# A change to a kernel

A Trainium2 kernel in raw Bass. Each change is traced through the code before it is run; then its result is given, and at the end why.

## The kernel

This version passes the check below.

~~~python
import concourse.bass as bass
from concourse import mybir
from contextlib import ExitStack
def dlrm_tower(nc, ids, dense, tables, ident, w1, b1, w2, b2, w3, out):
    fp32 = mybir.dt.float32
    i32 = mybir.dt.int32
    ALU = mybir.AluOpType
    ACT = mybir.ActivationFunctionType
    P = 128
    TILES = ids.shape[0]
    NT = len(tables)
    NF = NT + 1
    D = dense.shape[2]
    NJ = NF - 1
    HALF_K = 16
    SB = 2 * P
    STEP = 4
    TURNS = TILES // STEP
    N1, N2 = w1.shape[1], w2.shape[1]
    C1, C2 = N1 // P, N2 // P
    PIECES, FILL = pair_pieces(NF)
    ZC = len(FILL)
    GROUPS = (NF + 3) // 4
    PER_TURN = STEP * GROUPS // 2
    GATHERED = 16 * NT
    MOVED = 16 * len(PIECES)
    ctx = ExitStack()
    with ctx:
        def sb(name, shape, dt=fp32):
            return ctx.enter_context(nc.sbuf_tensor(name, shape, dt))
        def sem(name):
            return ctx.enter_context(nc.semaphore(name))
        idx = [sb(f"idx{q}", [P, NT], i32) for q in range(STEP)]
        rows = [sb(f"rows{q}", [P, NF, D]) for q in range(STEP)]
        feats = [sb(f"feats{q}", [D, P, NF]) for q in range(STEP)]
        denseT = [sb(f"denseT{u}", [D, 4, 2, 32]) for u in range(2)]
        gram = [sb(f"gram{u}", [NJ, NJ, SB]) for u in range(2)]
        pairs = [sb(f"pairs{u}", [P, ZC, SB]) for u in range(2)]
        h1 = sb("h1", [P, C1, SB])
        h2 = sb("h2", [P, C2, SB])
        y = sb("y", [1, TILES * P])
        ident_sb = sb("ident_sb", [P, P])
        w1_sb = sb("w1_sb", [P, ZC + 1, N1])
        w2_sb = sb("w2_sb", [P, C1, N2])
        w3_sb = sb("w3_sb", [P, C2])
        b1_sb = sb("b1_sb", [P, C1])
        b2_sb = sb("b2_sb", [P, C2])
        psum = ctx.enter_context(nc.psum_tensor("psum", [P, 8, 512], fp32))
        TP, GP, HP = (0, 1), (2, 3), (4, 5)
        idx_in = [sem(f"idx_in{q}") for q in range(STEP)]
        dense_in = [sem(f"dense_in{q}") for q in range(STEP)]
        gathered = [sem(f"gathered{q}") for q in range(STEP)]
        ident_in = sem("ident_in")
        weights_in = sem("weights_in")
        transposed = [sem(f"transposed{b}") for b in range(2)]
        feats_out = [sem(f"feats_out{b}") for b in range(2)]
        gram_done = [sem(f"gram_done{h}") for h in range(2)]
        gram_out = [sem(f"gram_out{h}") for h in range(2)]
        pairs_in = [sem(f"pairs_in{u}") for u in range(2)]
        mlp_a = sem("mlp_a")
        mlp_b = sem("mlp_b")
        relu_act = sem("relu_act")
        relu_dve = sem("relu_dve")
        y_out = sem("y_out")
        stored = sem("stored")
        tile_begun = sem("tile_begun")
        block = ctx.enter_context(nc.Block())
        def group_bank(q, g):
            return (GROUPS * q + g) % 2
        def groups_upto(q, g, b):
            n = GROUPS * q + g + 1
            return (n + 1) // 2 if b == 0 else n // 2
        @block.sync
        def _(sp):
            def load_tile(i, q, first):
                if not first:
                    sp.wait_ge(gathered[q], GATHERED * i)
                sp.dma_start(idx[q][:, :], ids[4 * i + q, :, :]).then_inc(idx_in[q], 16)
                if not first:
                    b = group_bank(q, GROUPS - 1)
                    sp.wait_ge(transposed[b], PER_TURN * (i - 1) + groups_upto(q, GROUPS - 1, b))
                sp.dma_start(rows[q][:, 0, :], dense[4 * i + q, :, :]).then_inc(dense_in[q], 16)
            def move_pairs(s, u):
                for h in range(2):
                    sp.wait_ge(gram_out[h], 8 * (s + 1))
                for c, p0, n, j0, w in PIECES:
                    sp.dma_start(pairs[u][p0:p0 + n * w, c, :],
                                 gram[u][0:n, j0 - 1:j0 - 1 + w, :]).then_inc(pairs_in[u], 16)
            load_tile(0, 0, True)
            sp.dma_start(ident_sb[:, :], ident).then_inc(ident_in, 16)
            for q in range(1, STEP):
                load_tile(0, q, True)
            sp.dma_start(w1_sb[:, :, :], w1.rearrange("(c p) n -> p c n", p=P)).then_inc(weights_in, 16)
            sp.dma_start(w2_sb[:, :, :], w2.rearrange("(c p) n -> p c n", p=P)).then_inc(weights_in, 16)
            sp.dma_start(w3_sb[:, :], w3).then_inc(weights_in, 16)
            sp.dma_start(b1_sb[:, :], b1).then_inc(weights_in, 16)
            sp.dma_start(b2_sb[:, :], b2).then_inc(weights_in, 16)
            def turn(i, first):
                for u in range(2):
                    if not first:
                        for q in (2 * u, 2 * u + 1):
                            load_tile(i, q, False)
                    if not (first and u == 0):
                        s = 2 * i + u - 1
                        move_pairs(s, 1 - u)
            turn(0, True)
            with sp.Fori(1, TURNS) as i:
                turn(i, False)
            move_pairs(2 * TURNS - 1, 1)
            sp.wait_ge(y_out, 2 * TURNS)
            sp.dma_start(out, y[:, :]).then_inc(stored, 16)
            sp.wait_ge(stored, 16)
        @block.gpsimd
        def _(pool):
            def turn(i, first):
                for q in range(STEP):
                    pool.wait_ge(idx_in[q], 16 * (i + 1))
                    if not first:
                        b = group_bank(q, GROUPS - 1)
                        pool.wait_ge(transposed[b], PER_TURN * (i - 1) + groups_upto(q, GROUPS - 1, b))
                    pool.sem_inc(tile_begun, 1)
                    for f in range(NT):
                        pool.indirect_dma_start(
                            out=rows[q][:, f + 1, :], out_offset=None, in_=tables[f],
                            in_offset=bass.IndirectOffsetOnAxis(ap=idx[q][:, f:f + 1], axis=0),
                        ).then_inc(gathered[q], 16)
            turn(0, True)
            with pool.Fori(1, TURNS) as i:
                turn(i, False)
        def copy_feats(eng, copy, b, q, i, first):
            u, t = q // 2, q % 2
            if not first:
                eng.wait_ge(gram_done[1], 4 * i + q - 3)
            for g in range(GROUPS):
                if group_bank(q, g) != b:
                    continue
                w = min(4, NF - 4 * g)
                eng.wait_ge(transposed[b], PER_TURN * i + groups_upto(q, g, b))
                if g == 0:
                    if not first:
                        eng.wait_ge(mlp_b, 2 * (2 * i + u - 2) + 1)
                    copy(denseT[u][:, :, t, :],
                         psum[:, TP[b], 0:P].rearrange("d (s k) -> d s k", s=4))
                copy(feats[q][:, :, 4 * g:4 * g + w],
                     psum[:, TP[b], 0:w * P].rearrange("d (f n) -> d n f", f=w)).then_inc(feats_out[b], 1)
        def copy_gram(eng, copy, h, q, i, first):
            u, t = q // 2, q % 2
            eng.wait_ge(gram_done[h], 4 * i + q + 1)
            if t == 0 and not first:
                eng.wait_ge(pairs_in[u], MOVED * i)
            dst = gram[u][:, :, :].rearrange("i j (s t h k) -> i j s t h k", s=4, t=2, h=2)
            for s in range(4):
                copy(dst[:, :, s, t, h, :],
                     psum[32 * s:32 * s + NJ, GP[h], 0:HALF_K * NJ].rearrange("i (k j) -> i j k", j=NJ),
                     ).then_inc(gram_out[h], 1)
        @block.scalar
        def _(act):
            def copy(o, x):
                return nc.scalar.activation(o, x, ACT.Copy)
            def relu_layer1(s):
                act.wait_ge(mlp_a, 2 * s + 1)
                for c in range(2):
                    nc.scalar.activation(h1[:, c, :], psum[:, HP[0], c * SB:(c + 1) * SB], ACT.Relu,
                                         bias=b1_sb[:, c:c + 1]).then_inc(relu_act, 1)
            def relu_layer2(s):
                act.wait_ge(mlp_a, 2 * s + 2)
                for c in range(C2):
                    nc.scalar.activation(h2[:, c, :], psum[:, HP[0], c * SB:(c + 1) * SB], ACT.Relu,
                                         bias=b2_sb[:, c:c + 1]).then_inc(relu_act, 1)
            def copy_y(s):
                act.wait_ge(mlp_b, 2 * s + 2)
                copy(y[:, bass.ds(s * SB, SB)], psum[0:1, HP[1], 0:SB]).then_inc(y_out, 1)
            def turn(i, first):
                for u in range(2):
                    mlp = not (first and u == 0)
                    s = 2 * i + u - 1
                    copy_feats(act, copy, 0, 2 * u, i, first)
                    copy_feats(act, copy, 0, 2 * u + 1, i, first)
                    if mlp:
                        relu_layer1(s)
                    copy_gram(act, copy, 0, 2 * u, i, first)
                    if mlp:
                        relu_layer2(s)
                    copy_gram(act, copy, 0, 2 * u + 1, i, first)
                    if mlp:
                        copy_y(s)
            act.wait_ge(weights_in, 16 * 5)
            turn(0, True)
            with act.Fori(1, TURNS) as i:
                turn(i, False)
            relu_layer1(2 * TURNS - 1)
            relu_layer2(2 * TURNS - 1)
            copy_y(2 * TURNS - 1)
        @block.vector
        def _(dve):
            def copy(o, x):
                return nc.vector.tensor_copy(o, x)
            def relu_layer1(s):
                dve.wait_ge(mlp_b, 2 * s + 1)
                for c in range(2, C1):
                    nc.vector.tensor_scalar(h1[:, c, :], psum[:, HP[1], (c - 2) * SB:(c - 1) * SB],
                                            b1_sb[:, c:c + 1], 0.0, ALU.add, ALU.max).then_inc(relu_dve, 1)
            def turn(i, first):
                for u in range(2):
                    copy_feats(dve, copy, 1, 2 * u, i, first)
                    copy_feats(dve, copy, 1, 2 * u + 1, i, first)
                    if not (first and u == 0):
                        relu_layer1(2 * i + u - 1)
                    copy_gram(dve, copy, 1, 2 * u, i, first)
                    copy_gram(dve, copy, 1, 2 * u + 1, i, first)
            dve.wait_ge(weights_in, 16 * 5)
            turn(0, True)
            with dve.Fori(1, TURNS) as i:
                turn(i, False)
            relu_layer1(2 * TURNS - 1)
        @block.tensor
        def _(pe):
            def transposes(i, q, first):
                pe.wait_ge(dense_in[q], 16 * (i + 1))
                pe.wait_ge(gathered[q], GATHERED * (i + 1))
                for g in range(GROUPS):
                    b = group_bank(q, g)
                    used = groups_upto(q, g, b) - 1
                    if not (first and used == 0):
                        pe.wait_ge(feats_out[b], PER_TURN * i + used)
                    for f in range(4 * g, min(4 * g + 4, NF)):
                        last = nc.tensor.transpose(psum[:, TP[b], (f - 4 * g) * P:(f - 4 * g + 1) * P],
                                                   rows[q][:, f, :], ident_sb[:, :])
                    last.then_inc(transposed[b], 1)
            def grams(i, q, first):
                for b in range(2):
                    pe.wait_ge(feats_out[b], PER_TURN * i + groups_upto(q, GROUPS - 1, b))
                for h in range(2):
                    if not (first and q == 0):
                        pe.wait_ge(gram_out[h], 4 * (4 * i + q))
                    for k in range(HALF_K):
                        for s in range(4):
                            n = 32 * s + HALF_K * h + k
                            last = nc.tensor.matmul(psum[32 * s:32 * s + NJ, GP[h], k * NJ:(k + 1) * NJ],
                                                    feats[q][:, n, 0:NJ], feats[q][:, n, 1:NF],
                                                    start=True, stop=True)
                    last.then_inc(gram_done[h], 1)
            def layer1(s, u, uses):
                pe.wait_ge(pairs_in[u], MOVED * uses)
                for half, done in ((0, mlp_a), (1, mlp_b)):
                    if not (isinstance(s, int) and s == 0):
                        pe.wait_ge(relu_act if half == 0 else y_out, 4 * s if half == 0 else s)
                    for c in (2 * half, 2 * half + 1):
                        o = psum[:, HP[half], (c % 2) * SB:(c % 2 + 1) * SB]
                        nc.tensor.matmul(o, w1_sb[:, ZC, c * P:(c + 1) * P],
                                         denseT[u][:, :, :, :].rearrange("d s t k -> d (s t k)"),
                                         start=True, stop=False)
                        for z in range(ZC):
                            last = nc.tensor.matmul(o, w1_sb[0:FILL[z], z, c * P:(c + 1) * P],
                                                    pairs[u][0:FILL[z], z, :],
                                                    start=False, stop=(z == ZC - 1))
                    last.then_inc(done, 1)
            def layer2(s):
                pe.wait_ge(relu_act, 4 * s + 2)
                pe.wait_ge(relu_dve, 2 * s + 2)
                for m in range(C2):
                    for c in range(C1):
                        last = nc.tensor.matmul(psum[:, HP[0], m * SB:(m + 1) * SB],
                                                w2_sb[:, c, m * P:(m + 1) * P], h1[:, c, :],
                                                start=(c == 0), stop=(c == C1 - 1))
                last.then_inc(mlp_a, 1)
            def layer3(s):
                pe.wait_ge(relu_act, 4 * s + 4)
                for m in range(C2):
                    last = nc.tensor.matmul(psum[0:1, HP[1], 0:SB], w3_sb[:, m:m + 1], h2[:, m, :],
                                            start=(m == 0), stop=(m == C2 - 1))
                last.then_inc(mlp_b, 1)
            def turn(i, first):
                for u in range(2):
                    mlp = not (first and u == 0)
                    s = 2 * i + u - 1
                    transposes(i, 2 * u, first)
                    transposes(i, 2 * u + 1, first)
                    if mlp:
                        layer1(s, 1 - u, i + u)
                    grams(i, 2 * u, first)
                    if mlp:
                        layer2(s)
                    grams(i, 2 * u + 1, first)
                    if mlp:
                        layer3(s)
            pe.wait_ge(ident_in, 16)
            pe.wait_ge(weights_in, 16 * 5)
            turn(0, True)
            with pe.Fori(1, TURNS) as i:
                turn(i, False)
            layer1(2 * TURNS - 1, 1, TURNS)
            layer2(2 * TURNS - 1)
            layer3(2 * TURNS - 1)
def pair_pieces(nf):
    sizes, top = [], nf - 1
    while top > 0:
        w = min(3, top)
        sizes.append((top, top - w + 1, w))
        top -= w
    fill, pieces = [], []
    for n, j0, w in sizes:
        c = next((c for c, x in enumerate(fill) if x + n * w <= 128), None)
        if c is None:
            c = len(fill)
            fill.append(0)
        pieces.append((c, fill[c], n, j0, w))
        fill[c] += n * w
    return pieces, fill
def kernel(**inputs):
    import numpy as np
    import concourse.bacc as bacc
    from concourse.bass_utils import run_bass_kernel_spmd
    ids = np.asarray(inputs["ids"])
    dense = np.asarray(inputs["r_dense_features"])
    w1 = np.asarray(inputs["W_top1"])
    batch, nt = ids.shape
    nf, d = nt + 1, dense.shape[1]
    def by_tile(a):
        return a.reshape(batch // 256, 4, 2, 32, -1).transpose(0, 2, 1, 3, 4).reshape(batch // 128, 128, -1)
    pieces, fill = pair_pieces(nf)
    rows = np.full((len(fill) + 1, 128), -1)
    row_of = {(i, j): n for n, (i, j) in enumerate(zip(*np.triu_indices(nf, 1)))}
    for c, p0, n, j0, w in pieces:
        for i in range(n):
            for jj in range(w):
                if i < j0 + jj:
                    rows[c, p0 + w * i + jj] = row_of[i, j0 + jj]
    rows[-1, :d] = len(row_of) + np.arange(d)
    padded = np.concatenate([w1, np.zeros((1, w1.shape[1]), w1.dtype)])
    arrays = {
        "ids": by_tile(ids),
        "dense": by_tile(dense),
        "ident": np.eye(128, dtype=np.float32),
        "w1": padded[rows.ravel()],
        "b1": np.asarray(inputs["b_top1"]).reshape(-1, 128).T,
        "w2": np.asarray(inputs["W_top2"]),
        "b2": np.asarray(inputs["b_top2"]).reshape(-1, 128).T,
        "w3": np.asarray(inputs["W_top3"]).reshape(-1, 128).T,
    }
    for f in range(nt):
        arrays[f"table{f}"] = np.asarray(inputs[f"tbl_{f}"])
    arrays = {k: np.ascontiguousarray(v) for k, v in arrays.items()}
    nc = bacc.Bacc("TRN2", target_bir_lowering=False, num_devices=1)
    ap = {k: nc.dram_tensor(k, v.shape, mybir.dt.from_np(v.dtype), kind="ExternalInput").ap()
          for k, v in arrays.items()}
    out = nc.dram_tensor("out", (1, batch), mybir.dt.float32, kind="ExternalOutput").ap()
    dlrm_tower(nc, ap["ids"], ap["dense"], [ap[f"table{f}"] for f in range(nt)], ap["ident"],
               ap["w1"], ap["b1"], ap["w2"], ap["b2"], ap["w3"], out)
    r = run_bass_kernel_spmd(nc, [arrays], core_ids=[0])
    return r.results[0]["out"].reshape(batch, 1)
~~~

## The check

Each version is built for the chip and then run in the instruction-level simulator with its race detector on. The run must end, and the outputs must be finite and agree with the reference within bounds. A version can fail by a data race, a semaphore race, a deadlock, NaN or inf, wrong values, a read of memory that it has not written, or a refusal by the build. The simulator fills memory that was never written with NaN and refuses most reads of bytes that still belong to an earlier tile.

## Change 1, to the kernel above

~~~diff
--- before.py
+++ after.py
@@ -1,263 +1,323 @@
 import concourse.bass as bass
 from concourse import mybir
 from contextlib import ExitStack
-def dlrm_tower(nc, ids, dense, tables, ident, w1, b1, w2, b2, w3, out):
+NUM_HOT = 8
+def dlrm_tower(nc, ids, dense, tables, ident, hot_ids, hot_tables, hot_rows, pick, w1, b1, w2, b2, w3, out):
     fp32 = mybir.dt.float32
+    fp32r = mybir.dt.float32r
+    fp16 = mybir.dt.float16
     i32 = mybir.dt.int32
     ALU = mybir.AluOpType
     ACT = mybir.ActivationFunctionType
     P = 128
-    TILES = ids.shape[0]
-    NT = len(tables)
-    NF = NT + 1
+    TURNS = ids.shape[0] // 2
+    NC = len(tables)
+    NH = len(hot_tables)
+    NR = NC + 1
+    NF = NR + NH
     D = dense.shape[2]
     NJ = NF - 1
     HALF_K = 16
     SB = 2 * P
-    STEP = 4
-    TURNS = TILES // STEP
+    HP_ROWS, HC = hot_rows.shape
+    SLOTS = 4
     N1, N2 = w1.shape[1], w2.shape[1]
     C1, C2 = N1 // P, N2 // P
     PIECES, FILL = pair_pieces(NF)
     ZC = len(FILL)
-    GROUPS = (NF + 3) // 4
-    PER_TURN = STEP * GROUPS // 2
-    GATHERED = 16 * NT
+    GROUPS = (NR + 3) // 4
+    FRONT = NH // 2 + GROUPS
+    GATHERED = 16 * NC
     MOVED = 16 * len(PIECES)
+    RELUS = C1 + C2
+    assert NH % SLOTS == 0 and C1 == 4 and C2 == 2 and NR + NH == 27
     ctx = ExitStack()
     with ctx:
         def sb(name, shape, dt=fp32):
             return ctx.enter_context(nc.sbuf_tensor(name, shape, dt))
         def sem(name):
             return ctx.enter_context(nc.semaphore(name))
-        idx = [sb(f"idx{q}", [P, NT], i32) for q in range(STEP)]
-        rows = [sb(f"rows{q}", [P, NF, D]) for q in range(STEP)]
-        feats = [sb(f"feats{q}", [D, P, NF]) for q in range(STEP)]
-        denseT = [sb(f"denseT{u}", [D, 4, 2, 32]) for u in range(2)]
-        gram = [sb(f"gram{u}", [NJ, NJ, SB]) for u in range(2)]
-        pairs = [sb(f"pairs{u}", [P, ZC, SB]) for u in range(2)]
+        idx = [sb(f"idx{t}", [P, NC], i32) for t in range(2)]
+        rows = [sb(f"rows{t}", [P, NR, D]) for t in range(2)]
+        feats = sb("feats", [D, 2, P, NF])
+        denseT = sb("denseT", [D, 4, 2, 32])
+        gram = sb("gram", [P, NJ * SB])
+        pairs = sb("pairs", [P, ZC, SB])
         h1 = sb("h1", [P, C1, SB])
         h2 = sb("h2", [P, C2, SB])
-        y = sb("y", [1, TILES * P])
+        y = sb("y", [1, TURNS * SB])
         ident_sb = sb("ident_sb", [P, P])
         w1_sb = sb("w1_sb", [P, ZC + 1, N1])
         w2_sb = sb("w2_sb", [P, C1, N2])
         w3_sb = sb("w3_sb", [P, C2])
         b1_sb = sb("b1_sb", [P, C1])
         b2_sb = sb("b2_sb", [P, C2])
+        hot_hi = sb("hot_hi", [P, NH, HC, D], fp32r)
+        hot_lo = sb("hot_lo", [P, NH, HC, D], fp32r)
+        onehot = [sb(f"onehot{n}", [P, HC, SB], fp32r) for n in range(SLOTS)]
+        hot_rows_sb = sb("hot_rows_sb", [P, HC])
+        hot_ids_sb = sb("hot_ids_sb", [NH, TURNS * SB], fp16)
+        pick_sb = sb("pick_sb", [NH, NH, P], fp16)
+        raw = [gram[0:HP_ROWS, n * HC * D:(n + 1) * HC * D] for n in range(SLOTS)]
+        raw_ids = gram[0:NH, SLOTS * HC * D:SLOTS * HC * D + TURNS * SB].bitcast(i32)
         psum = ctx.enter_context(nc.psum_tensor("psum", [P, 8, 512], fp32))
-        TP, GP, HP = (0, 1), (2, 3), (4, 5)
-        idx_in = [sem(f"idx_in{q}") for q in range(STEP)]
-        dense_in = [sem(f"dense_in{q}") for q in range(STEP)]
-        gathered = [sem(f"gathered{q}") for q in range(STEP)]
-        ident_in = sem("ident_in")
+        FP, GP, HP, IP = (0, 1), (2, 3), (4, 5), (6, 7)
+        idx_in = [sem(f"idx_in{t}") for t in range(2)]
+        dense_in = [sem(f"dense_in{t}") for t in range(2)]
+        gathered = [sem(f"gathered{t}") for t in range(2)]
+        raw_in = [sem(f"raw_in{n}") for n in range(SLOTS)]
+        ids_in = sem("ids_in")
+        consts_in = sem("consts_in")
         weights_in = sem("weights_in")
-        transposed = [sem(f"transposed{b}") for b in range(2)]
-        feats_out = [sem(f"feats_out{b}") for b in range(2)]
+        hot_split = sem("hot_split")
+        ids_cast = sem("ids_cast")
+        spread = sem("spread")
+        compared = sem("compared")
+        front = [sem(f"front{b}") for b in range(2)]
+        front_out = [sem(f"front_out{b}") for b in range(2)]
         gram_done = [sem(f"gram_done{h}") for h in range(2)]
         gram_out = [sem(f"gram_out{h}") for h in range(2)]
-        pairs_in = [sem(f"pairs_in{u}") for u in range(2)]
+        pairs_in = sem("pairs_in")
         mlp_a = sem("mlp_a")
         mlp_b = sem("mlp_b")
-        relu_act = sem("relu_act")
-        relu_dve = sem("relu_dve")
+        relu_out = sem("relu_out")
         y_out = sem("y_out")
         stored = sem("stored")
         tile_begun = sem("tile_begun")
         block = ctx.enter_context(nc.Block())
-        def group_bank(q, g):
-            return (GROUPS * q + g) % 2
-        def groups_upto(q, g, b):
-            n = GROUPS * q + g + 1
-            return (n + 1) // 2 if b == 0 else n // 2
+        def front_use(t, g):
+            n = NH + GROUPS * t + g
+            return n % 2, n // 2 + 1
+        def wait_transposed(eng, s, t):
+            b, n = front_use(t, GROUPS - 1)
+            eng.wait_ge(front[b], FRONT * s + n)
         @block.sync
         def _(sp):
-            def load_tile(i, q, first):
-                if not first:
-                    sp.wait_ge(gathered[q], GATHERED * i)
-                sp.dma_start(idx[q][:, :], ids[4 * i + q, :, :]).then_inc(idx_in[q], 16)
-                if not first:
-                    b = group_bank(q, GROUPS - 1)
-                    sp.wait_ge(transposed[b], PER_TURN * (i - 1) + groups_upto(q, GROUPS - 1, b))
-                sp.dma_start(rows[q][:, 0, :], dense[4 * i + q, :, :]).then_inc(dense_in[q], 16)
-            def move_pairs(s, u):
+            def load_tiles(s):
+                for t in range(2):
+                    sp.wait_ge(gathered[t], GATHERED * s)
+                    sp.dma_start(idx[t][:, :], ids[2 * s + t, :, :]).then_inc(idx_in[t], 16)
+                for t in range(2):
+                    wait_transposed(sp, s - 1, t)
+                    sp.dma_start(rows[t][:, 0, :], dense[2 * s + t, :, :]).then_inc(dense_in[t], 16)
+            def move_pairs(s):
                 for h in range(2):
                     sp.wait_ge(gram_out[h], 8 * (s + 1))
                 for c, p0, n, j0, w in PIECES:
-                    sp.dma_start(pairs[u][p0:p0 + n * w, c, :],
-                                 gram[u][0:n, j0 - 1:j0 - 1 + w, :]).then_inc(pairs_in[u], 16)
-            load_tile(0, 0, True)
-            sp.dma_start(ident_sb[:, :], ident).then_inc(ident_in, 16)
-            for q in range(1, STEP):
-                load_tile(0, q, True)
-            sp.dma_start(w1_sb[:, :, :], w1.rearrange("(c p) n -> p c n", p=P)).then_inc(weights_in, 16)
-            sp.dma_start(w2_sb[:, :, :], w2.rearrange("(c p) n -> p c n", p=P)).then_inc(weights_in, 16)
-            sp.dma_start(w3_sb[:, :], w3).then_inc(weights_in, 16)
-            sp.dma_start(b1_sb[:, :], b1).then_inc(weights_in, 16)
-            sp.dma_start(b2_sb[:, :], b2).then_inc(weights_in, 16)
-            def turn(i, first):
-                for u in range(2):
-                    if not first:
-                        for q in (2 * u, 2 * u + 1):
-                            load_tile(i, q, False)
-                    if not (first and u == 0):
-                        s = 2 * i + u - 1
-                        move_pairs(s, 1 - u)
-            turn(0, True)
-            with sp.Fori(1, TURNS) as i:
-                turn(i, False)
-            move_pairs(2 * TURNS - 1, 1)
-            sp.wait_ge(y_out, 2 * TURNS)
+                    sp.dma_start(pairs[p0:p0 + n * w, c, :],
+                                 gram[0:n, (j0 - 1) * SB:(j0 - 1 + w) * SB].rearrange(
+                                     "i (j b) -> i j b", j=w)).then_inc(pairs_in, 16)
+            for t in range(2):
+                sp.dma_start(idx[t][:, :], ids[t, :, :]).then_inc(idx_in[t], 16)
+            sp.dma_start(raw_ids, hot_ids).then_inc(ids_in, 16)
+            sp.dma_start(pick_sb[:, :, :], pick).then_inc(consts_in, 16)
+            sp.dma_start(hot_rows_sb[0:HP_ROWS, :], hot_rows).then_inc(consts_in, 16)
+            sp.dma_start(ident_sb[:, :], ident).then_inc(consts_in, 16)
+            for f in range(NH):
+                if f >= SLOTS:
+                    sp.wait_ge(hot_split, 2 * (f - SLOTS + 1))
+                sp.dma_start(raw[f % SLOTS], hot_tables[f].rearrange("(p c) d -> p (c d)", c=HC)
+                             ).then_inc(raw_in[f % SLOTS], 16)
+                if f == SLOTS - 1:
+                    for t in range(2):
+                        sp.dma_start(rows[t][:, 0, :], dense[t, :, :]).then_inc(dense_in[t], 16)
+                    sp.dma_start(w1_sb[:, :, :], w1.rearrange("(c p) n -> p c n", p=P)).then_inc(weights_in, 16)
+                    sp.dma_start(w2_sb[:, :, :], w2.rearrange("(c p) n -> p c n", p=P)).then_inc(weights_in, 16)
+                    sp.dma_start(w3_sb[:, :], w3).then_inc(weights_in, 16)
+                    sp.dma_start(b1_sb[:, :], b1).then_inc(weights_in, 16)
+                    sp.dma_start(b2_sb[:, :], b2).then_inc(weights_in, 16)
+            with sp.Fori(1, TURNS) as s:
+                load_tiles(s)
+                move_pairs(s - 1)
+            move_pairs(TURNS - 1)
+            sp.wait_ge(y_out, TURNS)
             sp.dma_start(out, y[:, :]).then_inc(stored, 16)
             sp.wait_ge(stored, 16)
         @block.gpsimd
         def _(pool):
-            def turn(i, first):
-                for q in range(STEP):
-                    pool.wait_ge(idx_in[q], 16 * (i + 1))
+            def turn(s, first):
+                for t in range(2):
+                    pool.wait_ge(idx_in[t], 16 * (s + 1))
                     if not first:
-                        b = group_bank(q, GROUPS - 1)
-                        pool.wait_ge(transposed[b], PER_TURN * (i - 1) + groups_upto(q, GROUPS - 1, b))
+                        wait_transposed(pool, s - 1, t)
                     pool.sem_inc(tile_begun, 1)
-                    for f in range(NT):
+                    for f in range(NC):
                         pool.indirect_dma_start(
-                            out=rows[q][:, f + 1, :], out_offset=None, in_=tables[f],
-                            in_offset=bass.IndirectOffsetOnAxis(ap=idx[q][:, f:f + 1], axis=0),
-                        ).then_inc(gathered[q], 16)
+                            out=rows[t][:, f + 1, :], out_offset=None, in_=tables[f],
+                            in_offset=bass.IndirectOffsetOnAxis(ap=idx[t][:, f:f + 1], axis=0),
+                        ).then_inc(gathered[t], 16)
             turn(0, True)
-            with pool.Fori(1, TURNS) as i:
-                turn(i, False)
-        def copy_feats(eng, copy, b, q, i, first):
-            u, t = q // 2, q % 2
-            if not first:
-                eng.wait_ge(gram_done[1], 4 * i + q - 3)
-            for g in range(GROUPS):
-                if group_bank(q, g) != b:
-                    continue
-                w = min(4, NF - 4 * g)
-                eng.wait_ge(transposed[b], PER_TURN * i + groups_upto(q, g, b))
-                if g == 0:
-                    if not first:
-                        eng.wait_ge(mlp_b, 2 * (2 * i + u - 2) + 1)
-                    copy(denseT[u][:, :, t, :],
-                         psum[:, TP[b], 0:P].rearrange("d (s k) -> d s k", s=4))
-                copy(feats[q][:, :, 4 * g:4 * g + w],
-                     psum[:, TP[b], 0:w * P].rearrange("d (f n) -> d n f", f=w)).then_inc(feats_out[b], 1)
-        def copy_gram(eng, copy, h, q, i, first):
-            u, t = q // 2, q % 2
-            eng.wait_ge(gram_done[h], 4 * i + q + 1)
-            if t == 0 and not first:
-                eng.wait_ge(pairs_in[u], MOVED * i)
-            dst = gram[u][:, :, :].rearrange("i j (s t h k) -> i j s t h k", s=4, t=2, h=2)
-            for s in range(4):
-                copy(dst[:, :, s, t, h, :],
-                     psum[32 * s:32 * s + NJ, GP[h], 0:HALF_K * NJ].rearrange("i (k j) -> i j k", j=NJ),
-                     ).then_inc(gram_out[h], 1)
+            with pool.Fori(1, TURNS) as s:
+                turn(s, False)
+        @block.vector
+        def _(dve):
+            def compare(s, f, first):
+                dve.wait_ge(spread, NH * s + f - f % 2 + 2)
+                if f >= SLOTS:
+                    dve.wait_ge(front[f % 2], FRONT * s + (f - SLOTS) // 2 + 1)
+                elif not first:
+                    dve.wait_ge(front[f % 2], FRONT * (s - 1) + (f + NH - SLOTS) // 2 + 1)
+                ids_b = psum[0:HP_ROWS, IP[f // 2 % 2], (f % 2) * SB:(f % 2 + 1) * SB]
+                nc.vector.tensor_tensor(
+                    onehot[f % SLOTS][0:HP_ROWS, :, :],
+                    ids_b.rearrange("p (o b) -> p o b", o=1).to_broadcast([HP_ROWS, HC, SB]),
+                    hot_rows_sb[0:HP_ROWS, :].rearrange("p (c o) -> p c o", o=1).to_broadcast(
+                        [HP_ROWS, HC, SB]),
+                    ALU.is_equal).then_inc(compared, 1)
+            def split(f):
+                dve.wait_ge(raw_in[f % SLOTS], 16 * (f // SLOTS + 1))
+                hi, lo = (x[0:HP_ROWS, f, :, :].rearrange("p c d -> p (c d)") for x in (hot_hi, hot_lo))
+                nc.vector.tensor_copy(hi, raw[f % SLOTS]).then_inc(hot_split, 1)
+                dve.wait_ge(hot_split, 2 * f + 1)
+                nc.vector.tensor_tensor(lo, raw[f % SLOTS], hi.bitcast(fp32), ALU.subtract).then_inc(hot_split, 1)
+            dve.wait_ge(ids_in, 16)
+            nc.vector.tensor_copy(hot_ids_sb[:, :], raw_ids).then_inc(ids_cast, 1)
+            dve.wait_ge(consts_in, 16 * 3)
+            for f in range(NH):
+                split(f)
+                if f >= SLOTS:
+                    compare(0, f - SLOTS, True)
+            for f in range(SLOTS, NH):
+                compare(0, f, True)
+            with dve.Fori(1, TURNS) as s:
+                for f in range(NH):
+                    compare(s, f, False)
         @block.scalar
         def _(act):
             def copy(o, x):
                 return nc.scalar.activation(o, x, ACT.Copy)
-            def relu_layer1(s):
+            def copy_hot(s, f):
+                act.wait_ge(front[f % 2], FRONT * s + f // 2 + 1)
+                copy(feats[:, :, :, NR + f].rearrange("d t n -> d (t n)"),
+                     psum[:, FP[f % 2], 0:SB]).then_inc(front_out[f % 2], 1)
+            def copy_rows(s, t):
+                for g in range(GROUPS):
+                    w = min(4, NR - 4 * g)
+                    b, n = front_use(t, g)
+                    act.wait_ge(front[b], FRONT * s + n)
+                    if g == 0:
+                        copy(denseT[:, :, t, :], psum[:, FP[b], 0:P].rearrange("d (s k) -> d s k", s=4))
+                    copy(feats[:, t, :, 4 * g:4 * g + w],
+                         psum[:, FP[b], 0:w * P].rearrange("d (f n) -> d n f", f=w)).then_inc(front_out[b], 1)
+            def copy_gram(s, t, first):
+                dst = gram[0:NJ, :].rearrange("i (j s t h k) -> i j s t h k", j=NJ, s=4, t=2, h=2)
+                if t == 0 and not first:
+                    act.wait_ge(pairs_in, MOVED * s)
+                for h in range(2):
+                    act.wait_ge(gram_done[h], 2 * s + t + 1)
+                    for q in range(4):
+                        copy(dst[:, :, q, t, h, :],
+                             psum[32 * q:32 * q + NJ, GP[h], 0:HALF_K * NJ].rearrange(
+                                 "i (k j) -> i j k", j=NJ)).then_inc(gram_out[h], 1)
+            def relu(dst, bias, bank, chunks):
+                for n, c in enumerate(chunks):
+                    nc.scalar.activation(dst[:, c, :], psum[:, bank, n * SB:(n + 1) * SB], ACT.Relu,
+                                         bias=bias[:, c:c + 1]).then_inc(relu_out, 1)
+            def layer1a(s):
                 act.wait_ge(mlp_a, 2 * s + 1)
-                for c in range(2):
-                    nc.scalar.activation(h1[:, c, :], psum[:, HP[0], c * SB:(c + 1) * SB], ACT.Relu,
-                                         bias=b1_sb[:, c:c + 1]).then_inc(relu_act, 1)
-            def relu_layer2(s):
+                relu(h1, b1_sb, HP[0], (0, 1))
+            def layer1b(s):
+                act.wait_ge(mlp_b, 2 * s + 1)
+                relu(h1, b1_sb, HP[1], (2, 3))
+            def layer2(s):
                 act.wait_ge(mlp_a, 2 * s + 2)
-                for c in range(C2):
-                    nc.scalar.activation(h2[:, c, :], psum[:, HP[0], c * SB:(c + 1) * SB], ACT.Relu,
-                                         bias=b2_sb[:, c:c + 1]).then_inc(relu_act, 1)
-            def copy_y(s):
+                relu(h2, b2_sb, HP[0], (0, 1))
+            def layer3(s):
                 act.wait_ge(mlp_b, 2 * s + 2)
                 copy(y[:, bass.ds(s * SB, SB)], psum[0:1, HP[1], 0:SB]).then_inc(y_out, 1)
-            def turn(i, first):
-                for u in range(2):
-                    mlp = not (first and u == 0)
-                    s = 2 * i + u - 1
-                    copy_feats(act, copy, 0, 2 * u, i, first)
-                    copy_feats(act, copy, 0, 2 * u + 1, i, first)
-                    if mlp:
-                        relu_layer1(s)
-                    copy_gram(act, copy, 0, 2 * u, i, first)
-                    if mlp:
-                        relu_layer2(s)
-                    copy_gram(act, copy, 0, 2 * u + 1, i, first)
-                    if mlp:
-                        copy_y(s)
+            def turn(s, first):
+                for f in range(0, 4):
+                    copy_hot(s, f)
+                if not first:
+                    layer1a(s - 1)
+                for f in range(4, 6):
+                    copy_hot(s, f)
+                if not first:
+                    layer1b(s - 1)
+                for f in range(6, NH):
+                    copy_hot(s, f)
+                if not first:
+                    layer2(s - 1)
+                copy_rows(s, 0)
+                if not first:
+                    layer3(s - 1)
+                copy_rows(s, 1)
+                copy_gram(s, 0, first)
+                copy_gram(s, 1, first)
             act.wait_ge(weights_in, 16 * 5)
             turn(0, True)
-            with act.Fori(1, TURNS) as i:
-                turn(i, False)
-            relu_layer1(2 * TURNS - 1)
-            relu_layer2(2 * TURNS - 1)
-            copy_y(2 * TURNS - 1)
-        @block.vector
-        def _(dve):
-            def copy(o, x):
-                return nc.vector.tensor_copy(o, x)
-            def relu_layer1(s):
-                dve.wait_ge(mlp_b, 2 * s + 1)
-                for c in range(2, C1):
-                    nc.vector.tensor_scalar(h1[:, c, :], psum[:, HP[1], (c - 2) * SB:(c - 1) * SB],
-                                            b1_sb[:, c:c + 1], 0.0, ALU.add, ALU.max).then_inc(relu_dve, 1)
-            def turn(i, first):
-                for u in range(2):
-                    copy_feats(dve, copy, 1, 2 * u, i, first)
-                    copy_feats(dve, copy, 1, 2 * u + 1, i, first)
-                    if not (first and u == 0):
-                        relu_layer1(2 * i + u - 1)
-                    copy_gram(dve, copy, 1, 2 * u, i, first)
-                    copy_gram(dve, copy, 1, 2 * u + 1, i, first)
-            dve.wait_ge(weights_in, 16 * 5)
-            turn(0, True)
-            with dve.Fori(1, TURNS) as i:
-                turn(i, False)
-            relu_layer1(2 * TURNS - 1)
+            with act.Fori(1, TURNS) as s:
+                turn(s, False)
+            for layer in (layer1a, layer1b, layer2, layer3):
+                layer(TURNS - 1)
         @block.tensor
         def _(pe):
-            def transposes(i, q, first):
-                pe.wait_ge(dense_in[q], 16 * (i + 1))
-                pe.wait_ge(gathered[q], GATHERED * (i + 1))
+            def spread_ids(s, f):
+                nc.tensor.matmul(psum[0:HP_ROWS, IP[f // 2 % 2], (f % 2) * SB:(f % 2 + 1) * SB],
+                                 pick_sb[:, f, 0:HP_ROWS], hot_ids_sb[:, bass.ds(s * SB, SB)],
+                                 start=True, stop=True).then_inc(spread, 1)
+            def hot(s, f, first, last_turn):
+                if f % 2 == 0:
+                    pe.wait_ge(compared, NH * s + f + 2)
+                if first:
+                    pe.wait_ge(hot_split, 2 * f + 2)
+                b, n = f % 2, f // 2
+                if not (first and n == 0):
+                    pe.wait_ge(front_out[b], FRONT * s + n)
+                for part in (hot_hi, hot_lo):
+                    for c in range(HC):
+                        last = nc.tensor.matmul(psum[:, FP[b], 0:SB], part[0:HP_ROWS, f, c, :],
+                                                onehot[f % SLOTS][0:HP_ROWS, c, :],
+                                                start=(part is hot_hi and c == 0),
+                                                stop=(part is hot_lo and c == HC - 1))
+                last.then_inc(front[b], 1)
+                if f % 2 == 0:
+                    for n in (f + 4, f + 5):
+                        if n < NH:
+                            spread_ids(s, n)
+                        elif not last_turn:
+                            spread_ids(s + 1, n - NH)
+            def transposes(s, t):
+                pe.wait_ge(dense_in[t], 16 * (s + 1))
+                pe.wait_ge(gathered[t], GATHERED * (s + 1))
                 for g in range(GROUPS):
-                    b = group_bank(q, g)
-                    used = groups_upto(q, g, b) - 1
-                    if not (first and used == 0):
-                        pe.wait_ge(feats_out[b], PER_TURN * i + used)
-                    for f in range(4 * g, min(4 * g + 4, NF)):
-                        last = nc.tensor.transpose(psum[:, TP[b], (f - 4 * g) * P:(f - 4 * g + 1) * P],
-                                                   rows[q][:, f, :], ident_sb[:, :])
-                    last.then_inc(transposed[b], 1)
-            def grams(i, q, first):
-                for b in range(2):
-                    pe.wait_ge(feats_out[b], PER_TURN * i + groups_upto(q, GROUPS - 1, b))
+                    b, n = front_use(t, g)
+                    pe.wait_ge(front_out[b], FRONT * s + n - 1)
+                    for f in range(4 * g, min(4 * g + 4, NR)):
+                        last = nc.tensor.transpose(psum[:, FP[b], (f - 4 * g) * P:(f - 4 * g + 1) * P],
+                                                   rows[t][:, f, :], ident_sb[:, :])
+                    last.then_inc(front[b], 1)
+            def grams(s, t, first):
+                for g in (GROUPS - 2, GROUPS - 1):
+                    b, n = front_use(t, g)
+                    pe.wait_ge(front_out[b], FRONT * s + n)
                 for h in range(2):
-                    if not (first and q == 0):
-                        pe.wait_ge(gram_out[h], 4 * (4 * i + q))
+                    if not (first and t == 0):
+                        pe.wait_ge(gram_out[h], 4 * (2 * s + t))
                     for k in range(HALF_K):
-                        for s in range(4):
-                            n = 32 * s + HALF_K * h + k
-                            last = nc.tensor.matmul(psum[32 * s:32 * s + NJ, GP[h], k * NJ:(k + 1) * NJ],
-                                                    feats[q][:, n, 0:NJ], feats[q][:, n, 1:NF],
+                        for q in range(4):
+                            n = 32 * q + HALF_K * h + k
+                            last = nc.tensor.matmul(psum[32 * q:32 * q + NJ, GP[h], k * NJ:(k + 1) * NJ],
+                                                    feats[:, t, n, 0:NJ], feats[:, t, n, 1:NF],
                                                     start=True, stop=True)
                     last.then_inc(gram_done[h], 1)
-            def layer1(s, u, uses):
-                pe.wait_ge(pairs_in[u], MOVED * uses)
-                for half, done in ((0, mlp_a), (1, mlp_b)):
-                    if not (isinstance(s, int) and s == 0):
-                        pe.wait_ge(relu_act if half == 0 else y_out, 4 * s if half == 0 else s)
-                    for c in (2 * half, 2 * half + 1):
-                        o = psum[:, HP[half], (c % 2) * SB:(c % 2 + 1) * SB]
-                        nc.tensor.matmul(o, w1_sb[:, ZC, c * P:(c + 1) * P],
-                                         denseT[u][:, :, :, :].rearrange("d s t k -> d (s t k)"),
-                                         start=True, stop=False)
-                        for z in range(ZC):
-                            last = nc.tensor.matmul(o, w1_sb[0:FILL[z], z, c * P:(c + 1) * P],
-                                                    pairs[u][0:FILL[z], z, :],
-                                                    start=False, stop=(z == ZC - 1))
-                    last.then_inc(done, 1)
+            def layer1(half, done):
+                for c in (2 * half, 2 * half + 1):
+                    o = psum[:, HP[half], (c % 2) * SB:(c % 2 + 1) * SB]
+                    nc.tensor.matmul(o, w1_sb[:, ZC, c * P:(c + 1) * P],
+                                     denseT[:, :, :, :].rearrange("d s t k -> d (s t k)"),
+                                     start=True, stop=False)
+                    for z in range(ZC):
+                        last = nc.tensor.matmul(o, w1_sb[0:FILL[z], z, c * P:(c + 1) * P],
+                                                pairs[0:FILL[z], z, :], start=False, stop=(z == ZC - 1))
+                last.then_inc(done, 1)
+            def layer1a(s):
+                pe.wait_ge(pairs_in, MOVED * (s + 1))
+                layer1(0, mlp_a)
+            def layer1b(s):
+                layer1(1, mlp_b)
             def layer2(s):
-                pe.wait_ge(relu_act, 4 * s + 2)
-                pe.wait_ge(relu_dve, 2 * s + 2)
+                pe.wait_ge(relu_out, RELUS * s + C1)
                 for m in range(C2):
                     for c in range(C1):
                         last = nc.tensor.matmul(psum[:, HP[0], m * SB:(m + 1) * SB],
@@ -265,33 +325,49 @@
                                                 start=(c == 0), stop=(c == C1 - 1))
                 last.then_inc(mlp_a, 1)
             def layer3(s):
-                pe.wait_ge(relu_act, 4 * s + 4)
+                pe.wait_ge(relu_out, RELUS * (s + 1))
                 for m in range(C2):
                     last = nc.tensor.matmul(psum[0:1, HP[1], 0:SB], w3_sb[:, m:m + 1], h2[:, m, :],
                                             start=(m == 0), stop=(m == C2 - 1))
                 last.then_inc(mlp_b, 1)
-            def turn(i, first):
-                for u in range(2):
-                    mlp = not (first and u == 0)
-                    s = 2 * i + u - 1
-                    transposes(i, 2 * u, first)
-                    transposes(i, 2 * u + 1, first)
-                    if mlp:
-                        layer1(s, 1 - u, i + u)
-                    grams(i, 2 * u, first)
-                    if mlp:
-                        layer2(s)
-                    grams(i, 2 * u + 1, first)
-                    if mlp:
-                        layer3(s)
-            pe.wait_ge(ident_in, 16)
+            def turn(s, first, last_turn, prev_used):
+                for f in range(0, 4):
+                    hot(s, f, first, last_turn)
+                if not first:
+                    if prev_used:
+                        pe.wait_ge(relu_out, RELUS * (s - 1))
+                    layer1a(s - 1)
+                for f in range(4, 6):
+                    hot(s, f, first, last_turn)
+                if not first:
+                    if prev_used:
+                        pe.wait_ge(y_out, s - 1)
+                    layer1b(s - 1)
+                for f in range(6, NH):
+                    hot(s, f, first, last_turn)
+                if not first:
+                    layer2(s - 1)
+                transposes(s, 0)
+                if not first:
+                    layer3(s - 1)
+                transposes(s, 1)
+                grams(s, 0, first)
+                grams(s, 1, first)
+            pe.wait_ge(consts_in, 16 * 3)
+            pe.wait_ge(ids_cast, 1)
+            for f in range(4):
+                spread_ids(0, f)
+            turn(0, True, False, False)
             pe.wait_ge(weights_in, 16 * 5)
-            turn(0, True)
-            with pe.Fori(1, TURNS) as i:
-                turn(i, False)
-            layer1(2 * TURNS - 1, 1, TURNS)
-            layer2(2 * TURNS - 1)
-            layer3(2 * TURNS - 1)
+            with pe.Fori(1, TURNS - 1) as s:
+                turn(s, False, False, True)
+            turn(TURNS - 1, False, True, True)
+            pe.wait_ge(relu_out, RELUS * (TURNS - 1))
+            layer1a(TURNS - 1)
+            pe.wait_ge(y_out, TURNS - 1)
+            layer1b(TURNS - 1)
+            layer2(TURNS - 1)
+            layer3(TURNS - 1)
 def pair_pieces(nf):
     sizes, top = [], nf - 1
     while top > 0:
@@ -314,8 +390,12 @@
     ids = np.asarray(inputs["ids"])
     dense = np.asarray(inputs["r_dense_features"])
     w1 = np.asarray(inputs["W_top1"])
-    batch, nt = ids.shape
-    nf, d = nt + 1, dense.shape[1]
+    tables = [np.asarray(inputs[f"tbl_{f}"]) for f in range(ids.shape[1])]
+    batch, d = dense.shape
+    nf = len(tables) + 1
+    hot = [f for f, x in enumerate(tables) if x.shape[0] == 1000][:NUM_HOT]
+    cold = [f for f in range(len(tables)) if f not in hot]
+    order = [0] + [f + 1 for f in cold + hot]
     def by_tile(a):
         return a.reshape(batch // 256, 4, 2, 32, -1).transpose(0, 2, 1, 3, 4).reshape(batch // 128, 128, -1)
     pieces, fill = pair_pieces(nf)
@@ -323,29 +403,34 @@
     row_of = {(i, j): n for n, (i, j) in enumerate(zip(*np.triu_indices(nf, 1)))}
     for c, p0, n, j0, w in pieces:
         for i in range(n):
-            for jj in range(w):
-                if i < j0 + jj:
-                    rows[c, p0 + w * i + jj] = row_of[i, j0 + jj]
+            for j in range(j0, j0 + w):
+                if i < j:
+                    rows[c, p0 + w * i + j - j0] = row_of[tuple(sorted((order[i], order[j])))]
     rows[-1, :d] = len(row_of) + np.arange(d)
     padded = np.concatenate([w1, np.zeros((1, w1.shape[1]), w1.dtype)])
+    by_tiles = by_tile(ids)
     arrays = {
-        "ids": by_tile(ids),
+        "ids": by_tiles[:, :, cold],
         "dense": by_tile(dense),
         "ident": np.eye(128, dtype=np.float32),
+        "hot_ids": by_tiles[:, :, hot].transpose(2, 0, 1).reshape(len(hot), batch),
+        "hot_rows": np.arange(1000, dtype=np.float32).reshape(125, 8),
+        "pick": np.repeat(np.eye(len(hot), dtype=np.float16)[:, :, None], 128, axis=2),
         "w1": padded[rows.ravel()],
         "b1": np.asarray(inputs["b_top1"]).reshape(-1, 128).T,
         "w2": np.asarray(inputs["W_top2"]),
         "b2": np.asarray(inputs["b_top2"]).reshape(-1, 128).T,
         "w3": np.asarray(inputs["W_top3"]).reshape(-1, 128).T,
     }
-    for f in range(nt):
-        arrays[f"table{f}"] = np.asarray(inputs[f"tbl_{f}"])
+    for f, x in enumerate(tables):
+        arrays[f"table{f}"] = x
     arrays = {k: np.ascontiguousarray(v) for k, v in arrays.items()}
     nc = bacc.Bacc("TRN2", target_bir_lowering=False, num_devices=1)
     ap = {k: nc.dram_tensor(k, v.shape, mybir.dt.from_np(v.dtype), kind="ExternalInput").ap()
           for k, v in arrays.items()}
     out = nc.dram_tensor("out", (1, batch), mybir.dt.float32, kind="ExternalOutput").ap()
-    dlrm_tower(nc, ap["ids"], ap["dense"], [ap[f"table{f}"] for f in range(nt)], ap["ident"],
+    dlrm_tower(nc, ap["ids"], ap["dense"], [ap[f"table{f}"] for f in cold], ap["ident"], ap["hot_ids"],
+               [ap[f"table{f}"] for f in hot], ap["hot_rows"], ap["pick"],
                ap["w1"], ap["b1"], ap["w2"], ap["b2"], ap["w3"], out)
     r = run_bass_kernel_spmd(nc, [arrays], core_ids=[0])
     return r.results[0]["out"].reshape(batch, 1)
~~~

### Trace

1. The hunks in order.
 - Signature and constants: `NUM_HOT = 8`, `fp32r`, `fp16`; the turn is now one pair of tiles, with `NC`, `NH`, `NR`, `FRONT`, `RELUS`.
 - Buffers: `feats`, `denseT`, `gram`, `pairs` become single. `hot_hi`, `hot_lo`, `onehot[4]`, `hot_ids_sb`, `pick_sb` are new, and `raw`/`raw_ids` are views of `gram`.
 - PSUM: `FP` 0,1; `GP` 2,3; `HP` 4,5; new `IP` 6,7. Semaphores `front`, `front_out`, `spread`, `compared`, `hot_split`, `raw_in` and others.
 - SP: setup loads of hot tables, then `load_tiles(s)`, `move_pairs(s - 1)`.
 - Pool: 18 gathers per tile.
 - DVE: only `split` and `compare`. ACT: every copy and relu.
 - PE: `spread_ids`, `hot`, and a peeled last turn.
 - Host: hot/cold order, `hot_rows`, `pick`, permuted w1 rows.

2. Sizes. The transposes fill `psum[:, FP[b], ...]` from `rows[t][:, f, :]`, so D=128. NF=27, NC=18, NR=19, NJ=26, GROUPS=5, FRONT=4+5=9. `pair_pieces(27)` gives pieces 78,69,60,51,42,33,24,15,4; fills 124,120,117,15; ZC=4, MOVED=144. The batch is not printed. Bytes per partition, fixed: idx 144, rows 19456, feats 27648, denseT 1024, gram 26624, pairs 4096, h1 4096, h2 2048, ident 512, w1 10240, w2 4096, w3/b1/b2 32, hot_hi and hot_lo 65536, onehot 32768, hot_rows 32, pick 2048: 200400. y plus hot_ids cost 6 bytes per sample. At batch 2048 that is 12288, total 212688 against about 208 KiB; rounding the small tensors to 32 bytes adds 112, so very little remains. It fits by this count at 2048 or less, and not at 2560. This rests on an unseen number.

3. `raw_ids` ends at column 4096 + batch; gram has 6656, so batch 2048 ends at 6144. In bounds under the same condition.

4. Can raw data be overwritten too early? The DMA for f=4 waits `hot_split` ≥ 2, i.e. hi and lo of f=0 done; f=7 waits 8. `raw_in[f % SLOTS]` is per slot, 16 then 32. ACT first writes gram after `gram_done`, which PE raises after `hot(0, 7)` waited `hot_split` ≥ 16 and after `ids_cast`. Closed by those waits. `lo` reads `hi` after `dve.wait_ge(hot_split, 2 * f + 1)`, the same-engine wait the Trainium skill calls for in its page "VectorE: DVE Perf Modes".

5. The id banks. Spreads 0..3 fill bank 6 (f=0,1) and 7 (2,3). Might DVE read half a bank while PE writes the other half? `compare(0,0)` waits `spread` ≥ 2, and `compare(0,1)` also 2, so both halves are written first. Spreads 4,5 go to bank 6 after `hot(0,0)` waited `compared` ≥ 2: both reads are over. In `hot(0,4)` n=8,9 become (1,0),(1,1) on bank 6 after `compared` ≥ 6; `hot(0,6)` gives (1,2),(1,3). Turn 3: compare(3,5) waits 24+5-1+2=30, the total after spreads 0..5. The last turn issues none past the end. No same-bank overlap.

6. Onehot slots. `compare(0,4)` rewrites slot 0 after `front[0]` ≥ 1, hot(0,0). `compare(1,0)` needs `front[0]` ≥ (0+4)//2+1=3, which is hot(0,4). `compare(1,3)` needs `front[1]` ≥ 4, hot(0,7). PE reads after `compared` 8s+f+2, covering the pair. Correct producer and consumer on each side.

7. Front banks. Uses per turn: 8 hot + 10 groups = 18, nine per bank, so parity repeats. `front_use(0,0)` is (0,5); (1,4) is use 17, bank 1, count 9. PE's `hot` waits 9s + f//2, a group waits 9s+n-1: each the previous copy in that bank. `denseT` is copied before the feats copy that increments; ACT is strict FIFO. Thus PE never enters a bank ACT still reads.

8. Single buffers. `copy_hot(s,0)` writes feats after ACT itself passed `gram_done` 2(s-1)+2 for both h, so grams(s-1) are finished. denseT(s) is written after layer1b(s-1): ACT has waited `mlp_b` 2(s-1)+1. pairs(s) is written after `gram_out` 8(s+1), whose grams PE issues after layer1b(s-1); the page "TensorE: Matmul & The Clock Gate" says MATMULs start and complete in program order. gram is rewritten after `pairs_in` ≥ 144s, all nine DMAs of s-1. Double buffering is not needed here.

9. MLP. In turn s, layer1a(s-1) enters bank 4 after `relu_out` 6(s-1), all relus of s-2. layer1b enters bank 5 after `y_out` s-1. layer2 waits 6(s-1)+4, the four h1 chunks; layer3 waits 6s. At s=1 the targets are 0, 0, 4, 6. Tail with TURNS=8: 42, 7, 46, 48. ACT produces in order 2,2,2 per tile pair. Counts meet exactly. Each `start=True` in a shared bank follows a finished group.

10. Does the order deadlock? Setup: DVE split(4) needs SP after `hot_split` ≥ 2, given by split(0). compare(0,0..3) use the initial four spreads; compare(0,4) needs spread 6, issued after hot(0,0), which needs only compared 2 and hot_split 2. hot(0,2) needs ACT's copy of f=0, after `weights_in` 80, and those DMAs go out at f==3, whose own raw load takes no wait. Middle turn: PE hot 4,5 need copies 2,3, which ACT makes before layer1a. PE layer2 precedes transposes(s,0), and ACT layer2 precedes copy_rows(s,0); layer3 is likewise matched. SP load_tiles(s) needs transposes(s-1), which need pairs s-2, moved in the previous trip. No cycle appears.

11. Gathers: `gathered[t]` reaches 288(s+1) only with all 18 landed; idx reload waits 288s. rows are rewritten after front[0] ≥ 9(s-1)+7 or front[1] ≥ 9(s-1)+9, the last group of each t. Nothing is left reading.

12. Operands. `compare` takes one PSUM and one SBUF input, both from partition 0, fp32 into fp32r: one PSUM input is the PSUM page's limit. spread is fp16 by fp16, ids at most 999, exact in fp16. hot is fp32r by fp32r, both written by DVE as fp32r, with M=128, N=256, K=125. The Trainium skill does not say what rounding fp32r takes; `lo` carries the remainder, so the sum stays close. The feats column merge strides t=128·27 and n=27, hence merges.

13. Values. Table row p*8+c matches `hot_rows` reshape(125, 8). hot_ids columns are tile*128+p, matching (t n). `order` lists dense, cold, hot as feats columns do; the sorted pair selects the w1 row. Rows with i ≥ j keep -1, the zero row; their gram values are finite.

14. Weighing. No fault was found in order, counts or values. What is left: the SBUF sum, which fits with very little to spare if the batch is 2048, and builder rules for fp32r. The riskiest new access is the DVE read of an id bank that PE rewrites, closed by `pe.wait_ge(compared, NH * s + f + 2)` and the pair-rounded `spread` wait. The forecast is a pass, with refusal for space as the first alternative.

Verdict before the run: it passes the check (chance of passing: 77 in 100).

### Result

The version passed the check.

## Why change 1 passed

A near version failed with a data race:

~~~text
PsumBankConflict: PSUM bank conflict (core 0): DVE READ(psum) and the earlier PE WRITE(psum) both use PSUM bank 6, partitions 0-31, and nothing orders them: the earlier instruction is PE instruction #2 and engine DVE is only synchronized with PE instructions through #1.
Prior Instruction I-712 :  PE Matmult out=[dt.float32@psum_set+3328:[[4096, 125], [1, 256]]] in=[dt.float16@hot_ids_sb_set:[[2048, 8], [1, 256]], dt.float16@pick_sb_set+128:[[1024, 8], [1, 125]]] start_tensor_calc=True stop_tensor_calc=True tile_size=(32, 128) tile_position=(0, 0)  update:S[spread]++1
[cut]
~~~

From that version to this one:

~~~diff
--- before.py
+++ after.py
@@ -153,5 +153,5 @@
         def _(dve):
             def compare(s, f, first):
-                dve.wait_ge(spread, NH * s + f + 1)
+                dve.wait_ge(spread, NH * s + f - f % 2 + 2)
                 if f >= SLOTS:
                     dve.wait_ge(front[f % 2], FRONT * s + (f - SLOTS) // 2 + 1)
~~~

The weakest place is the new id bank. `spread_ids` puts two 256-column halves into each `IP` bank, and DVE's `compare` reads one half at a time. The rule is on the Trainium skill's PSUM page: a PE write and a DVE read in one bank and quadrant collide even at disjoint columns, so ordering must be per bank and quadrant.

`dve.wait_ge(spread, NH * s + f - f % 2 + 2)` makes an even f wait for its partner's spread too: 2, not 1, at s=0, f=0. In the other direction, `pe.wait_ge(compared, NH * s + f + 2)` holds the next pair for that bank until both reads are over.

The near version waited `NH * s + f + 1`. That differs only for even f: `compare(0, 0)` passed at 1. The message shows the result: DVE synchronized through PE #1, while PE #2 writes bank 6. Its output offset 3328 is 6·512 + 256, the second half, and `pick_sb_set+128` marks f=1. So the reading instruction is most likely `compare(0, 0)`, though the printed part does not show that instruction. For odd f both formulas agree.

Whether the near version would collide on a chip was not run.

The trace in hindsight. The forecast was right. Step 5 decided it: it asked whether DVE could read one half while PE writes the other, and closed that with the pair-rounded wait, the very line the near version lacks. Only step 1's summary slips: besides `split` and `compare`, DVE casts the ids with `nc.vector.tensor_copy(hot_ids_sb[:, :], raw_ids)`, and `split` itself makes `hi` by a `tensor_copy`, so ACT does not make every copy. No later step rests on that. Steps 2, 3 and 14 rested on an unprinted batch. The message's row pitch of 2048 for `hot_ids_sb` fixes it: 200400 + 12288 = 212688, which is just under about 208 KiB, also after the trace's rounding, and `raw_ids` ends at 6144 of 6656. Step 12 left fp32r rounding open; the pass settles that the check's bounds hold, in the simulator only.

To carry over. When a change packs two matmul outputs into one PSUM bank and quadrant and another engine reads them separately, check that each read waits for every write to that bank and quadrant, and each later write for every read, not only for its own columns.
